# Thinning the cross-engine waits, nops and unused increments in the main edge loop's Tensor, Scalar and Vector streams

A Trainium2 kernel in raw Bass, reviewed for correctness before it was run.

## The reference

~~~python
import numpy as np
import jax
import jax.numpy as jnp
def _softmax(x, axis=-1):
    return jax.nn.softmax(x, axis=axis)
def _gelu(x):
    return jax.nn.gelu(x, approximate=True)
def _silu(x):
    return jax.nn.silu(x)
def _sigmoid(x):
    return jax.nn.sigmoid(x)
def _layernorm(x, axis=-1, eps=1e-05):
    m = jnp.mean(x, axis=axis, keepdims=True)
    v = jnp.var(x, axis=axis, keepdims=True)
    return (x - m) / jnp.sqrt(v + eps)
def _scatter_add(tgt, idx, src, axis=0):
    return tgt.at[idx].add(src)
def _segment_sum(src, seg, n):
    return jax.ops.segment_sum(src, seg, n)
kernel_name = 'mk_gnn_preln_d1_gnn_r8_450712'
def setup_inputs(seed: int=0):
    np.random.seed(seed)
    _w = jnp.asarray
    def _rec_inputs():
        import jax
        import jax.numpy as jnp
        _gk = jax.random.key(seed)
        x = -0.000202 + 1 * jax.random.normal(jax.random.fold_in(_gk, 1), (12500, 128), jnp.float32)
        src = jax.random.randint(jax.random.fold_in(_gk, 2), (200000,), 0, 12500, jnp.int32)
        dst = jnp.minimum((12500 * jax.random.uniform(jax.random.fold_in(_gk, 3), (200000,)) ** 2.0).astype(jnp.int32), 99999)
        _o = jnp.argsort(dst, stable=True)
        src = src[_o]
        dst = dst[_o]
        edge_attr_4 = -0.0005303 + 1.00001 * jax.random.normal(jax.random.fold_in(_gk, 12), (200000, 4), jnp.float32)
        edge_weight = jax.random.uniform(jax.random.fold_in(_gk, 13), (200000,), jnp.float32, 0.0, 5.99999)
        node_vec1 = jax.random.uniform(jax.random.fold_in(_gk, 14), (12500, 1), jnp.float32, 0.0, 1)
        return (x, src, dst, edge_attr_4, edge_weight, node_vec1)
    x, src, dst, edge_attr_4, edge_weight, node_vec1 = _rec_inputs()
    def _L0_gnn_setup():
        import jax, jax.numpy as jnp
        import numpy as np
        N_NODES = 6250
        N_EDGES = 62500
        MUL = 32
        NUM_RBF = 8
        CUTOFF = 6.0
        def _forward(node_input, node_attr, edge_sh_attr, edge_scalar_distances, edge_src, edge_dst, sc_ws, sc_wv, lin1_ws, lin1_wv, fc_w1, fc_w2, fc_w3, lin2_ws, lin2_wv, alpha_w):
            N = node_input.shape[0]
            dt = node_input.dtype
            d = edge_scalar_distances[:, None]
            freqs = jnp.arange(1, NUM_RBF + 1, dtype=dt) * (jnp.pi / CUTOFF)
            fd = d * freqs
            small = jnp.abs(fd) < 1e-06
            safe_fd = jnp.where(small, jnp.ones_like(fd), fd)
            rbf = jnp.where(small, jnp.ones_like(fd), jnp.sin(safe_fd) / safe_fd)
            cut = (d <= CUTOFF).astype(dt) * (0.5 * (jnp.cos(jnp.pi * d / CUTOFF) + 1.0))
            rbf = cut * rbf
            h = jax.nn.silu(rbf @ fc_w1 / jnp.sqrt(jnp.asarray(NUM_RBF, dt)))
            h = jax.nn.silu(h @ fc_w2 / jnp.sqrt(jnp.asarray(64.0, dt)))
            weight = h @ fc_w3 / jnp.sqrt(jnp.asarray(64.0, dt))
            w00, w01, w10, w11 = jnp.split(weight, 4, axis=1)
            x_s = node_input[:, :MUL]
            x_v = node_input[:, MUL:].reshape(N, MUL, 3)
            a = node_attr
            def fctp(xs, xv, ws, wv, n_in):
                inv = 1.0 / jnp.sqrt(jnp.asarray(n_in, dt))
                s = xs @ ws * a * inv
                v = jnp.einsum('nim,io->nom', xv, wv) * a[:, :, None] * inv
                return (s, v)
            sc_s, sc_v = fctp(x_s, x_v, sc_ws, sc_wv, MUL)
            l1_s, l1_v = fctp(x_s, x_v, lin1_ws, lin1_wv, MUL)
            gs = l1_s[edge_src]
            gv = l1_v[edge_src]
            sh0 = edge_sh_attr[:, 0:1]
            sh1 = edge_sh_attr[:, 1:4]
            o00 = w00 * gs * sh0
            o01 = w01[:, :, None] * gs[:, :, None] * sh1[:, None, :]
            o10 = w10[:, :, None] * gv * sh0[:, :, None]
            o11 = w11 * (jnp.einsum('ecm,em->ec', gv, sh1) / jnp.sqrt(jnp.asarray(3.0, dt)))
            msg_s = jnp.concatenate([o00, o11], axis=1)
            msg_v = jnp.concatenate([o01, o10], axis=1)
            cnt = jax.ops.segment_sum(jnp.ones((edge_dst.shape[0],), dt), edge_dst, num_segments=N)
            cnt = jnp.clip(cnt, 1.0)[:, None]
            agg_s = jax.ops.segment_sum(msg_s, edge_dst, num_segments=N) / cnt
            agg_v = jax.ops.segment_sum(msg_v, edge_dst, num_segments=N) / cnt[:, :, None]
            inv2 = 1.0 / jnp.sqrt(jnp.asarray(2 * MUL, dt))
            l2_s = agg_s @ lin2_ws * a * inv2
            l2_v = jnp.einsum('nim,io->nom', agg_v, lin2_wv) * a[:, :, None] * inv2
            alpha = jnp.tanh(agg_s @ alpha_w * a * inv2)
            out_s = sc_s + alpha * l2_s
            out_v = sc_v + alpha[:, :, None] * l2_v
            return jnp.concatenate([out_s, out_v.reshape(N, 3 * MUL)], axis=1)
        key = jax.random.key(seed)
        ks = jax.random.split(key, 16)
        f = jnp.float32
        return {'node_input': jax.random.normal(ks[0], (N_NODES, 4 * MUL), dtype=f), 'node_attr': jnp.ones((N_NODES, 1), dtype=f), 'edge_sh_attr': jax.random.normal(ks[1], (N_EDGES, 4), dtype=f), 'edge_scalar_distances': jax.random.uniform(ks[2], (N_EDGES,), dtype=f, minval=0.1, maxval=CUTOFF), 'edge_src': jax.random.randint(ks[3], (N_EDGES,), 0, N_NODES, dtype=jnp.int32), 'edge_dst': jax.random.randint(ks[4], (N_EDGES,), 0, N_NODES, dtype=jnp.int32), 'sc_ws': jax.random.normal(ks[5], (MUL, MUL), dtype=f), 'sc_wv': jax.random.normal(ks[6], (MUL, MUL), dtype=f), 'lin1_ws': jax.random.normal(ks[7], (MUL, MUL), dtype=f), 'lin1_wv': jax.random.normal(ks[8], (MUL, MUL), dtype=f), 'fc_w1': jax.random.normal(ks[9], (NUM_RBF, 64), dtype=f), 'fc_w2': jax.random.normal(ks[10], (64, 64), dtype=f), 'fc_w3': jax.random.normal(ks[11], (64, 4 * MUL), dtype=f), 'lin2_ws': jax.random.normal(ks[12], (2 * MUL, MUL), dtype=f), 'lin2_wv': jax.random.normal(ks[13], (2 * MUL, MUL), dtype=f), 'alpha_w': jax.random.normal(ks[14], (2 * MUL, 1), dtype=f) * 0.1}
    _L0_gnn_all = _L0_gnn_setup()
    _L0_gnn_in = {k: v for k, v in _L0_gnn_all.items() if k in ('sc_ws', 'sc_wv', 'lin1_ws', 'lin1_wv', 'fc_w1', 'fc_w2', 'fc_w3', 'lin2_ws', 'lin2_wv', 'alpha_w')}
    del _L0_gnn_all
    return {'x': x, 'src': src, 'dst': dst, 'edge_attr_4': edge_attr_4, 'edge_weight': edge_weight, 'node_vec1': node_vec1, 'L0_gnn_sc_ws': _L0_gnn_in['sc_ws'], 'L0_gnn_sc_wv': _L0_gnn_in['sc_wv'], 'L0_gnn_lin1_ws': _L0_gnn_in['lin1_ws'], 'L0_gnn_lin1_wv': _L0_gnn_in['lin1_wv'], 'L0_gnn_fc_w1': _L0_gnn_in['fc_w1'], 'L0_gnn_fc_w2': _L0_gnn_in['fc_w2'], 'L0_gnn_fc_w3': _L0_gnn_in['fc_w3'], 'L0_gnn_lin2_ws': _L0_gnn_in['lin2_ws'], 'L0_gnn_lin2_wv': _L0_gnn_in['lin2_wv'], 'L0_gnn_alpha_w': _L0_gnn_in['alpha_w']}
def reference(x, src, dst, edge_attr_4, edge_weight, node_vec1, L0_gnn_sc_ws, L0_gnn_sc_wv, L0_gnn_lin1_ws, L0_gnn_lin1_wv, L0_gnn_fc_w1, L0_gnn_fc_w2, L0_gnn_fc_w3, L0_gnn_lin2_ws, L0_gnn_lin2_wv, L0_gnn_alpha_w):
    import jax
    import jax.numpy as jnp
    def _L0_gnn_ref(node_input, node_attr, edge_sh_attr, edge_scalar_distances, edge_src, edge_dst, sc_ws, sc_wv, lin1_ws, lin1_wv, fc_w1, fc_w2, fc_w3, lin2_ws, lin2_wv, alpha_w):
        import jax, jax.numpy as jnp
        import numpy as np
        N_NODES = 6250
        N_EDGES = 62500
        MUL = 32
        NUM_RBF = 8
        CUTOFF = 6.0
        def _forward(node_input, node_attr, edge_sh_attr, edge_scalar_distances, edge_src, edge_dst, sc_ws, sc_wv, lin1_ws, lin1_wv, fc_w1, fc_w2, fc_w3, lin2_ws, lin2_wv, alpha_w):
            N = node_input.shape[0]
            dt = node_input.dtype
            d = edge_scalar_distances[:, None]
            freqs = jnp.arange(1, NUM_RBF + 1, dtype=dt) * (jnp.pi / CUTOFF)
            fd = d * freqs
            small = jnp.abs(fd) < 1e-06
            safe_fd = jnp.where(small, jnp.ones_like(fd), fd)
            rbf = jnp.where(small, jnp.ones_like(fd), jnp.sin(safe_fd) / safe_fd)
            cut = (d <= CUTOFF).astype(dt) * (0.5 * (jnp.cos(jnp.pi * d / CUTOFF) + 1.0))
            rbf = cut * rbf
            h = jax.nn.silu(rbf @ fc_w1 / jnp.sqrt(jnp.asarray(NUM_RBF, dt)))
            h = jax.nn.silu(h @ fc_w2 / jnp.sqrt(jnp.asarray(64.0, dt)))
            weight = h @ fc_w3 / jnp.sqrt(jnp.asarray(64.0, dt))
            w00, w01, w10, w11 = jnp.split(weight, 4, axis=1)
            x_s = node_input[:, :MUL]
            x_v = node_input[:, MUL:].reshape(N, MUL, 3)
            a = node_attr
            def fctp(xs, xv, ws, wv, n_in):
                inv = 1.0 / jnp.sqrt(jnp.asarray(n_in, dt))
                s = xs @ ws * a * inv
                v = jnp.einsum('nim,io->nom', xv, wv) * a[:, :, None] * inv
                return (s, v)
            sc_s, sc_v = fctp(x_s, x_v, sc_ws, sc_wv, MUL)
            l1_s, l1_v = fctp(x_s, x_v, lin1_ws, lin1_wv, MUL)
            gs = l1_s[edge_src]
            gv = l1_v[edge_src]
            sh0 = edge_sh_attr[:, 0:1]
            sh1 = edge_sh_attr[:, 1:4]
            o00 = w00 * gs * sh0
            o01 = w01[:, :, None] * gs[:, :, None] * sh1[:, None, :]
            o10 = w10[:, :, None] * gv * sh0[:, :, None]
            o11 = w11 * (jnp.einsum('ecm,em->ec', gv, sh1) / jnp.sqrt(jnp.asarray(3.0, dt)))
            msg_s = jnp.concatenate([o00, o11], axis=1)
            msg_v = jnp.concatenate([o01, o10], axis=1)
            cnt = jax.ops.segment_sum(jnp.ones((edge_dst.shape[0],), dt), edge_dst, num_segments=N)
            cnt = jnp.clip(cnt, 1.0)[:, None]
            agg_s = jax.ops.segment_sum(msg_s, edge_dst, num_segments=N) / cnt
            agg_v = jax.ops.segment_sum(msg_v, edge_dst, num_segments=N) / cnt[:, :, None]
            inv2 = 1.0 / jnp.sqrt(jnp.asarray(2 * MUL, dt))
            l2_s = agg_s @ lin2_ws * a * inv2
            l2_v = jnp.einsum('nim,io->nom', agg_v, lin2_wv) * a[:, :, None] * inv2
            alpha = jnp.tanh(agg_s @ alpha_w * a * inv2)
            out_s = sc_s + alpha * l2_s
            out_v = sc_v + alpha[:, :, None] * l2_v
            return jnp.concatenate([out_s, out_v.reshape(N, 3 * MUL)], axis=1)
        return _forward(node_input, node_attr, edge_sh_attr, edge_scalar_distances, edge_src, edge_dst, sc_ws, sc_wv, lin1_ws, lin1_wv, fc_w1, fc_w2, fc_w3, lin2_ws, lin2_wv, alpha_w)
    h = jnp.maximum(_layernorm(x, axis=-1), 0.0)
    x = x + _L0_gnn_ref(h, node_vec1, edge_attr_4, edge_weight, src, dst, L0_gnn_sc_ws, L0_gnn_sc_wv, L0_gnn_lin1_ws, L0_gnn_lin1_wv, L0_gnn_fc_w1, L0_gnn_fc_w2, L0_gnn_fc_w3, L0_gnn_lin2_ws, L0_gnn_lin2_wv, L0_gnn_alpha_w)
    return x
_drawn_inputs = setup_inputs
def setup_inputs(seed=0):
    import zlib
    import numpy as np
    out = dict(_drawn_inputs(seed))
    spreads = {}
    factors = {}
    for name, (base, spread) in spreads.items():
        noise = np.random.default_rng([zlib.crc32(name.encode()), seed]).standard_normal(out[name].shape)
        drawn = base * np.exp(spread * noise) if base else spread * noise
        out[name] = jnp.asarray(drawn.astype(out[name].dtype))
    for name, factor in factors.items():
        out[name] = (out[name] * factor).astype(out[name].dtype)
    return out
~~~

## The kernel before

This version passed the check below.

Parts that the change does not touch are left out, as marked.

~~~python
from contextlib import ExitStack
from dataclasses import dataclass
import numpy as np
import concourse.bass as bass
from concourse import mybir
F32 = mybir.dt.float32
I32 = mybir.dt.int32
ALU = mybir.AluOpType
ACT = mybir.ActivationFunctionType
AX_X = mybir.AxisListType.X
P = 128
NODES, DIM = 12500, 128
EDGES = 200000
MUL, RBF, HID = 32, 8, 64
CUTOFF = 6.0
EPS = 1e-5
TILES = 6
GROUP = TILES * P
SLOTS = 4
QUAD = SLOTS * GROUP
ITERS = EDGES // QUAD
assert EDGES - ITERS * QUAD <= GROUP
SEGS = 16
SEG = QUAD // SEGS
UNIT = 2 * SEG
UNITS = QUAD // (2 * UNIT)
EDGES_PAD = (ITERS + 2) * QUAD
GROUPS = (ITERS + 1) * SLOTS
OFFSET = [u * GROUP for u in range(SLOTS)]
PAIRS = TILES // 2
META = 5 * TILES
HALVES = 2
NEAR = P // HALVES
HALF_GROUP = GROUP // HALVES
assert HALF_GROUP == UNIT == PAIRS * P
NO_NODE = 1 << 20
RING = 3
NBLK = -(-NODES // P)
NB = 4
STEPS = NBLK // NB
REST = NBLK - STEPS * NB
REST_ROWS = [min(P, NODES - (STEPS * NB + j) * P) for j in range(REST)]
MSG = 8 * MUL
assert REST == 2 and NB == 4
assert STEPS % RING == 0 and (ITERS - 2 - STEPS) % RING == 0
ROUNDS = ((0, 17, 222), (17, 22, 249))
EARLY = ROUNDS[-1][1]
LATE0 = ROUNDS[0][2]
LOOPED = ITERS - 11
TAIL = NBLK - EARLY * NB
assert LOOPED * SLOTS < LATE0 and (LOOPED - STEPS) % RING == 0
ALPHA, COUNT, COLS = 0, DIM + 1, DIM + 2
LAST_ROWS = 112
assert PAIRS * LAST_ROWS >= EDGES - ITERS * QUAD and EDGES - ITERS * QUAD <= HALF_GROUP
WINDOW_STEPS = (9, 14, 19)
WIDEST_STEP = 20
SPAN = 4 * CUTOFF
TINY = 2e-5 / SPAN
FAR = 65536.0 / SPAN
ROUND = 1.5 * 2 ** 23
TURN = float(np.nextafter(np.float32(2 * np.pi), np.float32(0)))
# ... lines 62 to 73 left out
def turn_of(i):
    return Turn(i, i % RING, i // RING)
def turn_in(t, first, k):
    start = turn_of(first)
    return Turn(RING * t + first, start.phase, t + start.full).ahead(k)
def at_least(eng, sem, value):
    if not isinstance(value, int) or value > 0:
        eng.wait_ge(sem, value)
def gnn_kernel(nc, x, src, dst, sh, dist, node_vec, sc_ws, sc_wv, lin1_ws, lin1_wv,
               fc_w1, fc_w2, fc_w3, lin2_ws, lin2_wv, alpha_w, out):
    lin_table = nc.dram_tensor("lin_table", [NODES, DIM], F32, kind="Internal").ap()
    near_table = nc.dram_tensor("near_table", [GROUPS * P], F32, kind="Internal").ap()
    key_table = nc.dram_tensor("key_table", [GROUPS * GROUP], F32, kind="Internal").ap()
# ... lines 87 to 93 left out
    GB = len(group_blocks())
# ... lines 95 to 114 left out
    with ExitStack() as top:
        def sb(name, shape, dt=F32, ctx=top):
            return ctx.enter_context(nc.sbuf_tensor(name, shape, dt))
# ... lines 118 to 145 left out
        OB = 3
        lin_out = sb("lin_out", [P, OB, NB, DIM])
        lin_stored = [top.enter_context(nc.semaphore(f"lin_stored{b}")) for b in range(OB)]
        with ExitStack() as st:
            def s1(name, shape, dt=F32):
                return sb(name, shape, dt, st)
            def sem(name):
                return st.enter_context(nc.semaphore(name))
            XB, HB = 6, 3
# ... lines 155 to 191 left out
            psT = st.enter_context(nc.psum_tensor("psT", [P, 2, NB * P], F32))
            psN = st.enter_context(nc.psum_tensor("psN", [P, 2, NB, DIM], F32))
            psW = st.enter_context(nc.psum_tensor("psW", [P, 512], F32))
            psA = st.enter_context(nc.psum_tensor("psA", [P, 512], F32))
# ... lines 196 to 213 left out
            AGG = (NBLK + 1) * COLS
            PIECES = STEPS - 3
            WEIGHT_STEPS = STEPS - 5
# ... lines 217 to 221 left out
            with nc.Block() as block:
# ... lines 223 to 391 left out
                def _(dve):
# ... lines 393 to 473 left out
                    def near_turns():
                        dve.wait_ge(turns_spread, 1)
                        dve.tensor_scalar(near_end[:], psA[:, 2 * P:2 * P + 1], float(NEAR), None, ALU.mult).then_inc(place_step, 1)
                        dve.tensor_scalar(near_at[:], psA[:, 2 * P:2 * P + 1], -1.0, float(NEAR), ALU.add, ALU.mult).then_inc(place_step, 1)
                    for w in (w_lin1, w_sc_m, w1, w2, w_lin2, w3):
                        dve.memset(w[:], 0.0).then_inc(weights_zeroed, 1)
# ... lines 480 to 522 left out
        with ExitStack() as st:
# ... lines 524 to 526 left out
            def sem(name):
                sems.append(st.enter_context(nc.semaphore(name)))
# ... lines 529 to 563 left out
            ps_skip = st.enter_context(nc.psum_tensor("ps_skip", [P, NB * P], F32))
            ps_grown = ps_skip[:].rearrange("p (b c) -> p b c", c=DIM)
            ps_h1 = st.enter_context(nc.psum_tensor("ps_h1", [P, 512], F32))
            ps_h2 = st.enter_context(nc.psum_tensor("ps_h2", [P, 512], F32))
            ps_w = st.enter_context(nc.psum_tensor("ps_w", [P, 8 * P], F32))
            ps_near = st.enter_context(nc.psum_tensor("ps_near", [P, 512], F32))
            ps_sums = st.enter_context(nc.psum_tensor("ps_sums", [P, 512], F32))
            ps_meta = st.enter_context(nc.psum_tensor("ps_meta", [P, 512], F32))
            ps_k, ps_quot = ps_meta[:, SLOTS * META:SLOTS * META + SEG], ps_meta[:, 512 - SEG:]
            assert SLOTS * META + 2 * SEG <= 512
            def last_group(i):
                return isinstance(i, int) and i == ITERS
            def sums_bank(i):
# ... lines 577 to 605 left out
            x_landed, centered, rows_turned, hT_ready, sc_done, sc_scaled, skip_ready = (
                sem("x_landed"), sem("centered"), sem("rows_turned"), sem("hT_ready"), sem("sc_done"), sem("sc_scaled"), sem("skip_ready"))
            def w_part(i):
                return ps_w[:, 0:TILES * P].rearrange("p (t w c) -> p t w c", t=TILES, c=MUL)[:, :, i, :]
            def held(i):
# ... lines 611 to 617 left out
            def slot_tiles(s, u):
                return lin_g[:, u * TILES:(u + 1) * TILES]
            def loads(s):
                return 16 * (s.full + 1)
            def src_loads(s):
                return 16 * (s.full + (1 if s.phase else 0))
            def ps_slot(u):
                return ps_meta[:, u * META:(u + 1) * META]
            def ps_key(u):
                return ps_slot(u)[:, 4 * TILES:]
            def harm_col(t):
# ... lines 629 to 636 left out
            REST_X = 16 * REST
# ... lines 638 to 641 left out
            KEY_STEPS = HALVES
            NEAR_FIRST, NEAR_PER = GB + 3, 2
            NEAR_STEPS = [NEAR_FIRST + NEAR_PER * (b + 1) for b in range(GB)]
# ... lines 645 to 669 left out
            with nc.Fori(0, passes):
                nc.sync.sem_clear(range(sems[0].num, sems[0].num + len(sems)))
                nc.all_engine_barrier()
                with nc.Block() as block:
                    @block.sync
                    def _(sp):
                        def load_src(s):
                            sp.dma_start(by_halves(src_ix[:, s.phase]), src_rows(s.i)).then_inc(src_in[s.phase], 16)
                        def load_harm(s):
                            sp.dma_start(harm[:, s.phase].rearrange("p u (h k) -> p (u h) k", h=HALVES),
                                         sh[edges(s.i), :].rearrange("(u h p j) m -> p (u h) (j m)", u=SLOTS, h=HALVES, j=PAIRS)).then_inc(harm_in[s.phase], 16)
                        def load_key(s):
                            sp.dma_start(key_of[:, s.phase], key_table[edges(s.i)].rearrange("(u p t) -> p u t", u=SLOTS, t=TILES)).then_inc(key_in[s.phase], 16)
                        def load_near(s):
                            sp.dma_start(near_at_node[:, s.phase], near_table[bass.ds(s.i * (SLOTS * P), SLOTS * P)].rearrange("(u p) -> p u", p=P),
                                         allow_slow_non_contiguous=True).then_inc(near_in[s.phase], 16)
                        def load_dist(s):
                            part = dist[edges(s.i)].rearrange("(s c) -> s c", c=SEG)
                            sp.dma_start(dist_in[:, s.phase], part.unsqueeze(1).to_broadcast([SEGS, RBF, SEG])).then_inc(dist_landed[s.phase], 16)
                        def load_rest():
                            for b, rows in skip_rows(0):
# ... lines 691 to 734 left out
                        with sp.Fori(0, (ITERS - 2 - STEPS) // RING) as t:
                            for k in range(RING):
                                body(turn_in(t, 1 + STEPS, k), share=False)
                        sp.wait_ge(gathered[0], landed(turn_of(ITERS), 0))
                        sp.wait_ge(gathered[SLOTS - 1], landed(turn_of(ITERS - 1), SLOTS - 1))
                        sp.wait_ge(src_in[0], src_loads(turn_of(RING * (ITERS // RING))))
                        load_src(turn_of(0))
                        for c in range(RING):
                            last = turn_of(ITERS - (ITERS - c) % RING)
                            sp.wait_ge(src_in[c], src_loads(last) + (0 if c else 16))
                            sp.wait_ge(key_in[c], loads(last))
                            sp.wait_ge(harm_in[c], loads(last))
                            sp.wait_ge(near_in[c], loads(last))
                            sp.wait_ge(dist_landed[c], loads(turn_of(ITERS + 1 - (ITERS + 1 - c) % RING)))
                        sp.wait_ge(x_landed, REST_X + 16 * STEPS)
                    @block.gpsimd
                    def _(pool):
                        def gather(s, u, first=False):
                            if not first:
                                if u == 0:
                                    pool.wait_ge(src_in[s.phase], src_loads(s))
                                pool.wait_ge(near_ready, s.i * SLOTS + u - SLOTS + 1)
                                pool.nop(nofuse=True)
                            rows = slice(0, LAST_ROWS if isinstance(s.i, int) and s.i == ITERS else P)
                            tiles = range(TILES)[held(s.i)]
                            for k, t in enumerate(tiles):
                                if not first and k == 2:
                                    pool.wait_ge(sums_ready, s.i * SLOTS + u - SLOTS + 1)
                                    pool.nop(nofuse=True)
                                if not first and k == 4:
                                    pool.wait_ge(w_ready, s.i * SLOTS + u - 1)
                                    pool.nop(nofuse=True)
                                col = t % HALVES * PAIRS + t // HALVES
                                pool.indirect_dma_start(
                                    slot_tiles(s, u)[rows, t, :], None, lin_table,
                                    bass.IndirectOffsetOnAxis(ap=src_ix[rows, s.phase, u, col:col + 1], axis=0)).then_inc(gathered[u], 16)
                        for b in range(OB):
                            pool.wait_ge(lin_stored[b], 16 * (len(range(b, STEPS, OB)) + (REST if b == STEPS % OB else 0)))
                        for u in range(SLOTS):
                            gather(turn_of(0), u, first=True)
                        with pool.Fori(0, (ITERS - 2) // RING) as t:
                            for k in range(RING):
# ... lines 777 to 779 left out
                            gather(turn_of(ITERS - 1), u)
                        gather(turn_of(ITERS), 0)
                        for u in range(SLOTS):
                            pool.wait_ge(gathered[u], landed(turn_of(ITERS if u == 0 else ITERS - 1), u))
                        pool.dma_reset()
                    @block.tensor
                    def _(pe):
                        def layer1(i, k):
                            i, k = i + k // UNITS, k % UNITS
                            if k == 0:
                                pe.wait_ge(rbf_ready, i + 1)
                            at_least(pe, h1_ready, i * UNITS + k)
                            pe.nop(nofuse=True)
                            rows = slice(k * 4 * RBF, (k + 1) * 4 * RBF)
                            for part in range(2):
                                mm = pe.matmul(ps_h1[:, part * SEG:(part + 1) * SEG], w1[rows, 2 * k + part, :], rbf[rows, :],
                                               start=True, stop=True)
                            mm.then_inc(h1_done, 1)
                        def layer2(i, k):
                            i, k = i + k // UNITS, k % UNITS
                            pe.wait_ge(h1_ready, i * UNITS + k + 1)
                            at_least(pe, h2_ready, i * UNITS + k)
                            pe.nop(nofuse=True)
                            for lo in (0, HID):
                                mm = pe.matmul(ps_h2[lo:lo + HID, 0:UNIT], w2[lo:lo + HID, lo:lo + HID], h1[lo:lo + HID, k % 2, :], start=True, stop=True)
                            mm.then_inc(h2_done, 1)
                        def layer3(i, u):
                            i, u = i + u // SLOTS, u % SLOTS
                            pe.wait_ge(h2_ready, i * UNITS + u + 1)
                            at_least(pe, w_read, i * SLOTS + u)
                            cols = h2[:, u, :].rearrange("p (c j) -> p j c", j=PAIRS)
                            for j in range(PAIRS):
                                mm = pe.matmul(ps_w[:, 2 * j * P:(2 * j + 2) * P], cols[:, j, :], w3[:], start=True, stop=True)
                            mm.then_inc(w_ready, 1)
                        def near_layer(i, u):
                            n = i * SLOTS + u
                            pe.wait_ge(msg_ready, n + 1)
                            at_least(pe, near_copied, n)
                            pe.nop(nofuse=True)
                            for j in range(PAIRS):
                                for half in range(1 if isinstance(i, int) and i == ITERS else HALVES):
                                    t = j * HALVES + half
                                    mm = pe.matmul(ps_near[half * NEAR:(half + 1) * NEAR, 0:MSG + 1], onehot[:, u % 2, t, :], msg[:, u % 2, t, :],
                                                   start=(j == 0), stop=(j == PAIRS - 1))
                            mm.then_inc(near_ready, 1)
                        def segment_sum(i, u):
                            n = i * SLOTS + u
                            pe.wait_ge(near_copied, n + 1)
                            pe.wait_ge(far_ready, n + 1)
                            if not last_group(i):
                                at_least(pe, sumT_ready, n)
                                pe.wait_ge(agg_ready, n + 1)
                            pe.matmul(ps_l2(i)[:, COUNT:COLS], far_hot[:, u, :], near_sums[:, u % 2, MSG:], start=True, stop=True)
                            for c in range(2):
                                mm = pe.matmul(ps_sumT(i)[:, c * P:(c + 1) * P], near_sums[:, u % 2, c * P:(c + 1) * P], far_hot[:, u, :], start=True, stop=True)
                            mm.then_inc(sums_ready, 1)
                        def node_layer(i, u):
                            n = i * SLOTS + u
                            pe.wait_ge(sumT_ready, n + 1)
                            if not last_group(i):
                                pe.wait_ge(agg_ready, n + 1)
                            pe.matmul(ps_l2(i)[:, 0:1 + HID], sumT[:, u % 2, 0:P], w_lin2[:, 0, :], start=True, stop=True)
                            pe.matmul(ps_l2(i)[:, 1 + HID:COUNT], sumT[:, u % 2, P:], w_lin2[:, 1, 0:HID], start=True, stop=True).then_inc(l2_ready, 1)
                        def turn_rows(i):
                            pe.wait_ge(centered, i + 1)
                            at_least(pe, skip_ready, i)
                            for b, rows in skip_rows(i):
                                mm = pe.transpose(ps_skip[:, b * P:b * P + rows], rows_in[0:rows, b, :], ident[0:rows, 0:rows])
                            mm.then_inc(rows_turned, 1)
                        def skip_layer(i):
                            pe.wait_ge(hT_ready, i + 1)
                            for b, rows in skip_rows(i):
                                mm = pe.matmul(ps_skip[0:rows, b * P:(b + 1) * P], hT_in[:, b * P:b * P + rows], w_sc[:], start=True, stop=True)
                            mm.then_inc(sc_done, 1)
                        layer1(0, 0)
                        layer1(0, 1)
                        layer2(0, 0)
                        layer1(0, 2)
                        layer2(0, 1)
                        layer3(0, 0)
                        def body(i, share=False, last=False):
                            for u in range(SLOTS):
                                if share and u == 1:
                                    turn_rows(i)
                                layer3(i, u + 1)
                                near_layer(i, u)
                                if u > 0:
                                    node_layer(i, u - 1)
                                elif not isinstance(i, int) or i > 0:
                                    node_layer(i - 1, SLOTS - 1)
                                if not last or u + 3 <= SLOTS:
                                    layer1(i, u + 3)
                                if not last or u + 2 <= SLOTS:
                                    layer2(i, u + 2)
                                if last and u == SLOTS - 1:
                                    near_layer(ITERS, 0)
                                segment_sum(i, u)
                                if share and u == 1:
                                    skip_layer(i)
                        body(0, share=True)
# ... lines 880 to 888 left out
                    def _(act):
                        def distances(s):
                            act.wait_ge(dist_landed[s.phase], loads(s))
                            at_least(act, quot_ready, s.i)
                            act.activation(far[:], dist_in[:, s.phase], ACT.Abs, scale=float(1 / SPAN)).then_inc(far_step, 1)
                        def sines(i):
                            act.wait_ge(frac_ready, i + 1)
                            act.activation(frac[:], frac[:], ACT.Sin, scale=TURN).then_inc(sine_ready, 1)
                            act.wait_ge(sine_ready, i + 1)
                            act.activation(frac[:, 1, :], frac[:, 1, :], ACT.Square).then_inc(square_ready, 1)
                        def silu1(i, k):
                            i, k = i + k // UNITS, k % UNITS
                            act.wait_ge(h1_done, i * UNITS + k + 1)
                            at_least(act, h2_done, i * UNITS + k - 1)
                            act.activation(h1[:, k % 2, :], ps_h1[:, 0:UNIT], ACT.Silu,
                                           scale=float(RBF ** -0.5)).then_inc(h1_ready, 1)
                        def silu2(i, k):
                            i, k = i + k // UNITS, k % UNITS
                            act.wait_ge(h2_done, i * UNITS + k + 1)
                            at_least(act, w_ready, i * SLOTS - SLOTS + k + 1)
                            act.activation(h2[:, k, :], ps_h2[:, 0:UNIT], ACT.Silu,
                                           scale=float(HID ** -0.5)).then_inc(h2_ready, 1)
                        def scale_lin(s, u):
                            s, u = s.ahead(u // SLOTS), u % SLOTS
                            n = s.i * SLOTS + u
                            wait_rows(act, s, u)
                            act.wait_ge(harm_in[s.phase], loads(s))
                            at_least(act, w_s_ready, n - 1)
                            for j in range(TILES)[held(s.i)]:
                                last = act.activation(lin_sh0[:, u % 2, j, :], slot_tiles(s, u)[:, j, :], ACT.Copy,
                                                      scale=harm[:, s.phase, u, harm_col(j):harm_col(j) + 1])
                            last.then_inc(lin_sh0_ready, 1)
                        def copy_near(i, u):
                            n = i * SLOTS + u
                            act.wait_ge(near_ready, n + 1)
                            at_least(act, l2_ready, n - 1)
                            act.activation(near_sums[:, u % 2, :], ps_near[:, 0:MSG + 1], ACT.Copy).then_inc(near_copied, 1)
                        def copy_sums(i, u):
                            act.wait_ge(sums_ready, i * SLOTS + u + 1)
                            act.activation(sumT[:, u % 2, :], ps_sumT(i), ACT.Copy).then_inc(sumT_ready, 1)
                        def center(i):
                            act.wait_ge(x_landed, REST_X + 16 * i)
                            for b, rows in skip_rows(i):
                                last = act.activation(rows_in[0:rows, b, :], x_in[0:rows, b, :], ACT.Relu, bias=minus_mean[0:rows, bass.ds(skip_block(i, b), 1)])
                            last.then_inc(centered, 1)
                        def copy_rows(i):
                            act.wait_ge(rows_turned, i + 1)
                            blk, rows = skip_rows(i)[-1]
# ... lines 937 to 947 left out
                        def grow_early(n):
                            act.wait_ge(early_gain_set, round_of(n) + 1)
                            act.wait_ge(agg_ready, slot_of(n) + 1)
                            at_least(act, early_new_ready, n)
                            for j in range(NB):
                                blk = n * NB + j
# ... lines 954 to 967 left out
                        for u in range(2):
                            scale_lin(turn_of(0), u)
                        def body(s, share=False, last=False):
                            i = s.i
                            for u in range(SLOTS):
                                if u == 0:
                                    sines(i + 1)
                                if u == 1 and not last:
                                    distances(s.ahead(2))
                                copy_near(i, u)
                                if share and u == 1:
                                    copy_rows(i)
                                if share and u == 2:
                                    scale_sc(i)
                                if not last or u + 3 <= SLOTS:
                                    silu1(i, u + 3)
                                if not last or u + 2 <= SLOTS:
                                    silu2(i, u + 2)
                                if share and u == 0:
                                    center(i)
                                if last and u == SLOTS - 1:
# ... lines 989 to 1012 left out
                    def _(dve):
                        def advance():
                            dve.tensor_scalar(near_at[:], near_at[:], float(NEAR), None, ALU.add).then_inc(state_step, 1)
                            dve.wait_ge(state_step, 1)
                            dve.tensor_tensor(wrap[:], near_at[:], near_end[:], ALU.is_ge).then_inc(state_step, 1)
# ... lines 1018 to 1029 left out
                            for b in range(GB):
                                dve.tensor_tensor(near_node[:, b, :].rearrange("p (h r) -> p h r", h=HALVES),
                                                  iota1[:, 0:NEAR].unsqueeze(1).to_broadcast([P, HALVES, NEAR]),
                                                  near_lo[:, b, :].unsqueeze(2).to_broadcast([P, HALVES, NEAR]), ALU.add).then_inc(near_step, 1)
                            dve.wait_ge(near_step, GB)
                            dve.tensor_copy(near_node_i[:], near_node).then_inc(near_step, 1)
# ... lines 1036 to 1055 left out
                        def quotient(s):
                            i = s.i
                            at_least(dve, rbf_ready, i)
                            dve.wait_ge(far_step, 2 * i + 2)
                            dve.wait_ge(frac_ready, i + 1)
                            dve.reciprocal(ps_quot, far[:]).then_inc(recip_done, 1)
                            dve.wait_ge(recip_done, i + 1)
                            dve.scalar_tensor_tensor(out=ps_quot, in0=dist_in[:, s.phase], scalar=CUTOFF, in1=ps_quot,
                                                     op0=ALU.is_le, op1=ALU.mult).then_inc(quot_ready, 1)
                        dve.memset(msg[:, :, :, MSG:], 1.0).then_inc(agg_ready, 1)
                        advance()
                        keys(0)
                        def fractions(i):
# ... lines 1069 to 1071 left out
                            dve.tensor_scalar(ps_k, far[:], per_turn[:, 0:1], ROUND, ALU.mult, ALU.add).then_inc(k_ready, 1)
                            at_least(dve, rbf_ready, i)
                            dve.tensor_scalar(ps_quot, far[:], ROUND / 2, -ROUND / 2, ALU.add, ALU.add).then_inc(half_ready, 1)
                            dve.wait_ge(k_ready, 2 * i + 1)
                            dve.tensor_scalar(ps_k, ps_k, -ROUND, None, ALU.add).then_inc(k_ready, 1)
                            dve.wait_ge(half_ready, i + 1)
                            at_least(dve, square_ready, i)
                            dve.tensor_tensor(frac[:, 1, :], far[:], ps_quot, ALU.subtract)
                            dve.wait_ge(k_ready, 2 * i + 2)
                            dve.scalar_tensor_tensor(out=frac[:, 0, :], in0=far[:], scalar=per_turn[:, 0:1], in1=ps_k,
                                                     op0=ALU.mult, op1=ALU.subtract).then_inc(frac_ready, 1)
                        def basis(i):
                            dve.wait_ge(square_ready, i + 1)
                            dve.wait_ge(quot_ready, i + 1)
                            dve.scalar_tensor_tensor(out=ps_quot, in0=frac[:, 1, :], scalar=-1.0, in1=ps_quot,
                                                     op0=ALU.add, op1=ALU.mult).then_inc(cut_ready, 1)
                            at_least(dve, h1_done, i * UNITS)
                            dve.wait_ge(cut_ready, i + 1)
                            dve.tensor_tensor(rbf[:], frac[:, 0, :], ps_quot, ALU.mult).then_inc(rbf_ready, 1)
                        def products(s, u):
                            s, u = s.ahead(u // SLOTS), u % SLOTS
                            i = s.i
                            if u == 0:
                                dve.wait_ge(harm_in[s.phase], loads(s))
                                dve.wait_ge(key_in[s.phase], loads(s))
                                dve.wait_ge(near_in[s.phase], loads(s))
                            dve.tensor_copy(ps_slot(u)[:, 0:4 * TILES].rearrange("p (j h m) -> p j h m", j=PAIRS, h=HALVES),
                                            harm[:, s.phase, u].rearrange("p (h j m) -> p j h m", h=HALVES, j=PAIRS)).then_inc(harm_ready, 1)
                            dve.tensor_copy(ps_key(u), key_of[:, s.phase, u]).then_inc(meta_ready, 1)
                            wait_rows(dve, s, u)
                            h = held(i)
                            dve.wait_ge(harm_ready, i * SLOTS + u + 1)
                            dve.tensor_tensor(lin_sh[:, h], lin_v(s, u)[:, h], sh_vec(u)[:, h], ALU.mult).then_inc(lin_sh_ready, 1)
                        def columns(s, u):
                            s, u = s.ahead(u // SLOTS), u % SLOTS
                            i = s.i
                            n = i * SLOTS + u
                            h = held(i)
                            far = dve.tensor_scalar(far_hot[:, u, :], iota1[:], near_at_node[:, s.phase, u:u + 1], None, ALU.is_equal)
                            if isinstance(i, int) and i == ITERS:
                                far.then_inc(far_set, 1)
                                dve.wait_ge(far_set, 1)
                                far = dve.memset(far_hot[NEAR:, u, :], 0.0)
                            far.then_inc(far_ready, 1)
                            at_least(dve, near_ready, n - 1)
                            dve.wait_ge(meta_ready, n + 1)
                            dve.tensor_tensor(onehot[:, u % 2, h], iota1[:, 0:NEAR].unsqueeze(1).to_broadcast([P, TILES, NEAR])[:, h],
                                              ps_key(u).unsqueeze(2).to_broadcast([P, TILES, NEAR])[:, h], ALU.is_equal).then_inc(onehot_ready, 1)
                            dve.wait_ge(lin_sh_ready, n + 1)
                            dve.tensor_reduce(dot[:, h], lin_sh[:, h].rearrange("p t m c -> p t c m"), AX_X, ALU.add).then_inc(dot_ready, 1)
                        def late(s, u, sooner=None):
                            s, u = s.ahead(u // SLOTS), u % SLOTS
                            i = s.i
                            n = i * SLOTS + u
                            o00, o11, o01, o10 = message(u)
                            h = held(i)
                            scaled = lin_sh0[:, u % 2]
                            dve.wait_ge(w_ready, n + 1)
                            dve.wait_ge(lin_sh0_ready, n + 1)
                            dve.tensor_tensor(o10[:, h], scaled[:, h, MUL:].rearrange("p t (m c) -> p t m c", m=3), spread_m(w_part(2))[:, h],
                                              ALU.mult).then_inc(o10_ready, 1)
                            dve.tensor_tensor(o00[:, h], scaled[:, h, 0:MUL], w_part(0)[:, h], ALU.mult).then_inc(o00_ready, 1)
                            dve.tensor_tensor(w_s[:, h], w_part(1)[:, h], lin_s(s, u)[:, h], ALU.mult).then_inc(w_s_ready, 1)
                            dve.wait_ge(dot_ready, n + 1)
                            dve.scalar_tensor_tensor(out=o11[:, h], in0=dot[:, h], scalar=float(3 ** -0.5), in1=w_part(3)[:, h],
                                                     op0=ALU.mult, op1=ALU.mult).then_inc(w_read, 1)
                            if sooner:
                                accumulate(*sooner)
                            dve.wait_ge(w_s_ready, n + 1)
                            dve.tensor_tensor(o01[:, h], spread_m(w_s[:])[:, h], sh_vec(u)[:, h], ALU.mult).then_inc(msg_ready, 1)
                        def early_scales(r):
                            cols = round_blocks(r)
                            dve.tensor_scalar(early[:, 0, cols], sums_of[:, cols, COUNT], 1.0, None, ALU.max).then_inc(early_step, 1)
                            dve.wait_ge(early_step, 4 * r + 1)
# ... lines 1146 to 1154 left out
                        def add_early(n):
                            dve.wait_ge(early_grown_ready, n + 1)
                            at_least(dve, early_stored[n % 2], 16 * (n // 2))
                            for part in range(2):
                                last = dve.tensor_tensor(in_parts(early_new[n % 2])[part], by_parts(ps_grown)[part],
                                                         in_parts(skip_of[:, n * NB:(n + 1) * NB, :])[part], ALU.add)
                            last.then_inc(early_new_ready, 1)
                        def skip_sum(i):
                            dve.wait_ge(sc_scaled, i + 1)
                            if isinstance(i, int):
                                for b, rows in skip_rows(i):
                                    lo = skip_block(i, b) * DIM
# ... lines 1167 to 1171 left out
                        def accumulate(i, u):
                            n = i * SLOTS + u
                            g = i * SLOTS + OFFSET[u] // GROUP
                            blk = dve.value_load(blk_i[0:1, bass.ds(g, 1)], min_val=0, max_val=NBLK - 1)
                            dve.wait_ge(l2_ready, n + 1)
                            dve.wait_ge(agg_ready, n + 1)
                            if scales_in(i, u) is not None:
                                dve.wait_ge(early_step, 4 * scales_in(i, u) + 4)
                            if early_step_in(i, u) is not None:
                                dve.wait_ge(early_grown_ready, early_step_in(i, u) + 1)
                            for k, (part, added) in enumerate(((at_lo, lo_added), (at_hi, agg_ready))):
                                rows = agg[:, bass.ds(blk * COLS + k * COLS, COLS)]
                                dve.scalar_tensor_tensor(out=rows, in0=ps_l2(i), scalar=part[:, bass.ds(g, 1)],
# ... lines 1185 to 1197 left out
                        columns(turn_of(0), 1)
                        def body(s, share=False, last=False):
                            i = s.i
                            for u in range(SLOTS):
# ... lines 1202 to 1239 left out
        with ExitStack() as st:
            def s3(name, shape, dt=F32):
                return sb(name, shape, dt, st)
            def sem(name):
                return st.enter_context(nc.semaphore(name))
            OWN = NB - 1
# ... lines 1246 to 1259 left out
            LAST = STEPS - EARLY
# ... lines 1261 to 1319 left out
def kernel(x, src, dst, edge_attr_4, edge_weight, node_vec1, L0_gnn_sc_ws, L0_gnn_sc_wv, L0_gnn_lin1_ws, L0_gnn_lin1_wv,
# ... lines 1321 to 1335 left out
    for name, a in inputs.items():
        arrays[f"in_{name}"] = np.ascontiguousarray(a)
        args.append(nc.dram_tensor(f"in_{name}", arrays[f"in_{name}"].shape, mybir.dt.from_np(arrays[f"in_{name}"].dtype),
                                   kind="ExternalInput").ap())
    args.append(nc.dram_tensor("out_dram", (NODES, DIM), F32, kind="ExternalOutput").ap())
# ... lines 1341 to 1343 left out
~~~

## The change

The main loop makes its engines wait on many semaphores whose condition an earlier wait on the same engine, or a chain through another engine, already guarantees. The change drops those waits from `layer2`, `near_layer`, `segment_sum`, `node_layer`, `silu1`, `silu2`, `scale_lin` and `copy_near`, along with the nops beside them, the nop in `layer1` and three increments on the Vector engine. Explicit waits stay in the two opening `layer2` calls, the final `near_layer`, and the first slot of each turn in `scale_lin`. Arithmetic and buffers stay the same, and the engines spend less time on synchronization.

~~~diff
--- before.py
+++ after.py
@@ -788,19 +788,17 @@
                             i, k = i + k // UNITS, k % UNITS
                             if k == 0:
                                 pe.wait_ge(rbf_ready, i + 1)
                             at_least(pe, h1_ready, i * UNITS + k)
-                            pe.nop(nofuse=True)
                             rows = slice(k * 4 * RBF, (k + 1) * 4 * RBF)
                             for part in range(2):
                                 mm = pe.matmul(ps_h1[:, part * SEG:(part + 1) * SEG], w1[rows, 2 * k + part, :], rbf[rows, :],
                                                start=True, stop=True)
                             mm.then_inc(h1_done, 1)
-                        def layer2(i, k):
+                        def layer2(i, k, first=False):
                             i, k = i + k // UNITS, k % UNITS
-                            pe.wait_ge(h1_ready, i * UNITS + k + 1)
-                            at_least(pe, h2_ready, i * UNITS + k)
-                            pe.nop(nofuse=True)
+                            if first:
+                                pe.wait_ge(h1_ready, k + 1)
                             for lo in (0, HID):
                                 mm = pe.matmul(ps_h2[lo:lo + HID, 0:UNIT], w2[lo:lo + HID, lo:lo + HID], h1[lo:lo + HID, k % 2, :], start=True, stop=True)
                             mm.then_inc(h2_done, 1)
                         def layer3(i, u):
@@ -813,10 +811,10 @@
                             mm.then_inc(w_ready, 1)
                         def near_layer(i, u):
                             n = i * SLOTS + u
                             pe.wait_ge(msg_ready, n + 1)
-                            at_least(pe, near_copied, n)
-                            pe.nop(nofuse=True)
+                            if isinstance(i, int) and i == ITERS:
+                                pe.wait_ge(near_copied, n)
                             for j in range(PAIRS):
                                 for half in range(1 if isinstance(i, int) and i == ITERS else HALVES):
                                     t = j * HALVES + half
                                     mm = pe.matmul(ps_near[half * NEAR:(half + 1) * NEAR, 0:MSG + 1], onehot[:, u % 2, t, :], msg[:, u % 2, t, :],
@@ -824,21 +822,17 @@
                             mm.then_inc(near_ready, 1)
                         def segment_sum(i, u):
                             n = i * SLOTS + u
                             pe.wait_ge(near_copied, n + 1)
-                            pe.wait_ge(far_ready, n + 1)
                             if not last_group(i):
-                                at_least(pe, sumT_ready, n)
                                 pe.wait_ge(agg_ready, n + 1)
                             pe.matmul(ps_l2(i)[:, COUNT:COLS], far_hot[:, u, :], near_sums[:, u % 2, MSG:], start=True, stop=True)
                             for c in range(2):
                                 mm = pe.matmul(ps_sumT(i)[:, c * P:(c + 1) * P], near_sums[:, u % 2, c * P:(c + 1) * P], far_hot[:, u, :], start=True, stop=True)
                             mm.then_inc(sums_ready, 1)
                         def node_layer(i, u):
                             n = i * SLOTS + u
                             pe.wait_ge(sumT_ready, n + 1)
-                            if not last_group(i):
-                                pe.wait_ge(agg_ready, n + 1)
                             pe.matmul(ps_l2(i)[:, 0:1 + HID], sumT[:, u % 2, 0:P], w_lin2[:, 0, :], start=True, stop=True)
                             pe.matmul(ps_l2(i)[:, 1 + HID:COUNT], sumT[:, u % 2, P:], w_lin2[:, 1, 0:HID], start=True, stop=True).then_inc(l2_ready, 1)
                         def turn_rows(i):
                             pe.wait_ge(centered, i + 1)
@@ -852,11 +846,11 @@
                                 mm = pe.matmul(ps_skip[0:rows, b * P:(b + 1) * P], hT_in[:, b * P:b * P + rows], w_sc[:], start=True, stop=True)
                             mm.then_inc(sc_done, 1)
                         layer1(0, 0)
                         layer1(0, 1)
-                        layer2(0, 0)
+                        layer2(0, 0, first=True)
                         layer1(0, 2)
-                        layer2(0, 1)
+                        layer2(0, 1, first=True)
                         layer3(0, 0)
                         def body(i, share=False, last=False):
                             for u in range(SLOTS):
                                 if share and u == 1:
@@ -898,31 +892,28 @@
                             act.activation(frac[:, 1, :], frac[:, 1, :], ACT.Square).then_inc(square_ready, 1)
                         def silu1(i, k):
                             i, k = i + k // UNITS, k % UNITS
                             act.wait_ge(h1_done, i * UNITS + k + 1)
-                            at_least(act, h2_done, i * UNITS + k - 1)
                             act.activation(h1[:, k % 2, :], ps_h1[:, 0:UNIT], ACT.Silu,
                                            scale=float(RBF ** -0.5)).then_inc(h1_ready, 1)
                         def silu2(i, k):
                             i, k = i + k // UNITS, k % UNITS
                             act.wait_ge(h2_done, i * UNITS + k + 1)
-                            at_least(act, w_ready, i * SLOTS - SLOTS + k + 1)
                             act.activation(h2[:, k, :], ps_h2[:, 0:UNIT], ACT.Silu,
                                            scale=float(HID ** -0.5)).then_inc(h2_ready, 1)
                         def scale_lin(s, u):
                             s, u = s.ahead(u // SLOTS), u % SLOTS
                             n = s.i * SLOTS + u
                             wait_rows(act, s, u)
-                            act.wait_ge(harm_in[s.phase], loads(s))
-                            at_least(act, w_s_ready, n - 1)
+                            if u == 0:
+                                act.wait_ge(harm_in[s.phase], loads(s))
                             for j in range(TILES)[held(s.i)]:
                                 last = act.activation(lin_sh0[:, u % 2, j, :], slot_tiles(s, u)[:, j, :], ACT.Copy,
                                                       scale=harm[:, s.phase, u, harm_col(j):harm_col(j) + 1])
                             last.then_inc(lin_sh0_ready, 1)
                         def copy_near(i, u):
                             n = i * SLOTS + u
                             act.wait_ge(near_ready, n + 1)
-                            at_least(act, l2_ready, n - 1)
                             act.activation(near_sums[:, u % 2, :], ps_near[:, 0:MSG + 1], ACT.Copy).then_inc(near_copied, 1)
                         def copy_sums(i, u):
                             act.wait_ge(sums_ready, i * SLOTS + u + 1)
                             act.activation(sumT[:, u % 2, :], ps_sumT(i), ACT.Copy).then_inc(sumT_ready, 1)
@@ -1115,9 +1106,9 @@
                             far.then_inc(far_ready, 1)
                             at_least(dve, near_ready, n - 1)
                             dve.wait_ge(meta_ready, n + 1)
                             dve.tensor_tensor(onehot[:, u % 2, h], iota1[:, 0:NEAR].unsqueeze(1).to_broadcast([P, TILES, NEAR])[:, h],
-                                              ps_key(u).unsqueeze(2).to_broadcast([P, TILES, NEAR])[:, h], ALU.is_equal).then_inc(onehot_ready, 1)
+                                              ps_key(u).unsqueeze(2).to_broadcast([P, TILES, NEAR])[:, h], ALU.is_equal)
                             dve.wait_ge(lin_sh_ready, n + 1)
                             dve.tensor_reduce(dot[:, h], lin_sh[:, h].rearrange("p t m c -> p t c m"), AX_X, ALU.add).then_inc(dot_ready, 1)
                         def late(s, u, sooner=None):
                             s, u = s.ahead(u // SLOTS), u % SLOTS
@@ -1128,10 +1119,10 @@
                             scaled = lin_sh0[:, u % 2]
                             dve.wait_ge(w_ready, n + 1)
                             dve.wait_ge(lin_sh0_ready, n + 1)
                             dve.tensor_tensor(o10[:, h], scaled[:, h, MUL:].rearrange("p t (m c) -> p t m c", m=3), spread_m(w_part(2))[:, h],
-                                              ALU.mult).then_inc(o10_ready, 1)
-                            dve.tensor_tensor(o00[:, h], scaled[:, h, 0:MUL], w_part(0)[:, h], ALU.mult).then_inc(o00_ready, 1)
+                                              ALU.mult)
+                            dve.tensor_tensor(o00[:, h], scaled[:, h, 0:MUL], w_part(0)[:, h], ALU.mult)
                             dve.tensor_tensor(w_s[:, h], w_part(1)[:, h], lin_s(s, u)[:, h], ALU.mult).then_inc(w_s_ready, 1)
                             dve.wait_ge(dot_ready, n + 1)
                             dve.scalar_tensor_tensor(out=o11[:, h], in0=dot[:, h], scalar=float(3 ** -0.5), in1=w_part(3)[:, h],
                                                      op0=ALU.mult, op1=ALU.mult).then_inc(w_read, 1)
~~~

## The check

The check is the build for the chip, then a run in the instruction-level simulator with its race detector on. The run must end, and the outputs must be finite and agree with the reference within bounds. The ways it can end:

A. it passes
B. a data race: two accesses to the same memory (SBUF, PSUM or DRAM) that nothing orders, a PSUM bank conflict among them
C. a semaphore race: a wait that different increments can meet, or an increment or clear that is not ordered with a wait and can change what the wait sees
D. deadlock or hang: instructions wait on each other for ever, whether the build finds the cycle, the simulator stops, or the run times out
E. NaN or inf turns up in an output or on the way
F. wrong values: finite, but they differ from the reference by more than the check allows
G. a read of memory that was never written or still holds another tile's data, or an access out of bounds
H. the build refuses the kernel: no space, an operand or instruction that the hardware rules do not allow, or a check of the builder such as low-precision accumulation
I. the chip stops the program with an error

## The review, before the run

Sizes: GROUP = 768, QUAD = 3072, SEG = 192, UNIT = 384, so UNITS = SLOTS = 4. Below, m = 4i+k numbers the units and n = 4i+u numbers the slots. Existing code already relies on in-order completion within an engine, since only the `last` or `mm` of a run increments. A wait on such an increment therefore covers all earlier compute on the signalling engine, though not the DMAs it issued.

**`layer2`, buffer h1 (RAW).** In the body, `layer1(i, u + 3)` waits `h1_ready` ≥ 4i+u+3, which is what `layer2(i, u + 2)` needs. In the last body at u=2 there is no `layer1`. There `layer3(i, 3)` waits `h2_ready` ≥ 4i+4, and that increment's `silu2(i, 3)` follows `silu1(i, 4)` on ACT. Safe.

**`layer2`, bank ps_h2 (WAR), steady state.** Unit m overwrites what `silu2` of m-1 reads, so it needs `h2_ready` ≥ m. `layer3(i, u + 1)` runs just before and waits for 4i+u+2 = m. Safe, including u=3.

**`layer2`, bank ps_h2, prologue.** The order is `layer1(0, 0)`, `layer1(0, 1)`, `layer2(0, 0, first=True)`, `layer1(0, 2)`, `layer2(0, 1, first=True)`, `layer3(0, 0)`. The old `layer2(0, 1)` waited `h2_ready` ≥ 1. The new one waits only `h1_ready` ≥ 2, which `layer1(0, 2)` had already awaited. The first `h2_ready` wait on PE is now in `layer3(0, 0)`, after the overwrite.

`silu2(0, 0)` reads `ps_h2[:, 0:UNIT]` and `layer2(0, 1)` writes the same columns. They are ordered only if ACT issues `silu2(0, 0)` before `silu1(0, 1)`. ACT's opening is not shown. Its body issues `silu1(i, u+3)` then `silu2(i, u+2)`, and PE's opening has the same one-unit lead. The natural opening is therefore `silu1(0,0)`, `silu1(0,1)`, `silu2(0,0)`, `silu1(0,2)`, `silu2(0,1)`. In that order, `h1_ready` = 2 says nothing about `silu2(0, 0)`. The Trainium skill's PSUM page also makes a TensorE write against a ScalarE read in one bank and quadrant a collision. This place deserves the least trust.

**`near_layer`, ps_near.** `segment_sum` of n-1 waits `near_copied` ≥ n earlier on PE. The final `near_layer(ITERS, 0)` runs before `segment_sum(i, 3)` and keeps its own wait. Safe.

**`segment_sum`.** `far_ready` is covered by `near_layer`'s `msg_ready` ≥ n+1, because `columns` precedes `late` on DVE; the onehot read already relied on that. `sumT_ready` ≥ n is what the preceding `node_layer` of n-1 waits for. Safe.

**`node_layer`.** The same `agg_ready` ≥ n+1 was awaited by `segment_sum` of n. Safe.

**`silu1`, h1 slot m%2.** It needs `layer2` of m-2. `silu2` of m-2 precedes it on ACT with `h2_done` ≥ m-1. Safe in the body, and in the expected opening.

**`silu2`, h2 slot.** It needs `layer3` of m-4. It waits `h2_done` ≥ m+1, and `layer2` of m follows that `layer3` on PE. Safe.

**`scale_lin`.** One `harm_in` wait at u=0 covers the turn's later slots on ACT. The prologue starts two slots ahead, so `scale_lin` of n follows `copy_near` of n-2. That wait reaches `late` of n-2 through `near_ready` and `msg_ready`, so lin_sh0 is free. Safe.

**`copy_near`, near_sums.** `near_layer` of n follows `segment_sum` of n-2 on PE, including at ITERS. Safe.

**Dropped increments.** No visible wait uses `onehot_ready`, `o10_ready` or `o00_ready`. The later `msg_ready` covers those writes. A hidden wait would hang, but nothing suggests one.

**Nops.** `layer3` already had two waits without a nop, so their removal looks like a speed matter only.

Shapes, dtypes, allocation and numerics are unchanged. The prologue overlap is a missing order whatever the simulated timing gives, so an ordering-based detector should report it.

Chances: A 30%, B 60%, C 2%, D 3%, E 1%, F 2%, G 1%, H 1%, I 0%.

Forecast: B

## The result

The version failed with a data race.

~~~text
PsumBankConflict: PSUM bank conflict (core 0): Activation READ(ps_h2) and the earlier PE WRITE(ps_h2) both use PSUM bank 2, partitions 0-31, and nothing orders them: the earlier instruction is PE instruction #212 and engine Activation is only synchronized with PE instructions through #209. Two engines may not access one 2048-byte PSUM bank within the same 32-partition quadrant at the same time, reads included and whether or not their bytes overlap (here partitions 0-63 on PE and 0-127 on Activation): the bank is one single-ported RAM per partition and the hardware does not arbitrate. On trn2 the NEFF runs to completion and NRT reports TRAINIUM_NC_ERROR_TYPE_PSUM_COLLISION (NRT_EXEC_COMPLETED_WITH_ERR, code 1004), a colliding read can return corrupted data and a colliding Activation or DVE write is mostly dropped; measured for every pairing of a PE write, an Activation read or write and a DVE read or write in one block, clean across quadrants and across banks. Order the two with a semaphore wait, or put them on different banks. (neuron-cc's scheduler fences such pairs, in a pass concourse does not run; Tile serializes the accesses to each PSUM bank.)
Prior Instruction I-2180 :  PE Matmult wait:S[h1_ready]>=2 out=[dt.float32@ps_h2_set:[[512, 64], [1, 384]]] in=[dt.float32@h1_set+384:[[768, 64], [1, 384]], dt.float32@w2_set:[[128, 64], [1, 64]]] start_tensor_calc=True stop_tensor_calc=True tile_size=(64, 64) tile_position=(0, 0) 
Current Instruction I-2690 : ACT Activation wait:S[h2_done]>=1 out=[dt.float32@h2_set:[[1536, 128], [1, 384]]] in=[dt.float32@ps_h2_set:[[512, 128], [1, 384]], 0, 0.125, 0] func=ActivationFunctionType.Silu  update:S[h2_ready]++1
~~~

## The repair

A later version passed the same check. Against the failing version:

~~~diff
--- before.py
+++ after.py
@@ -792,18 +792,19 @@
                             rows = slice(k * 4 * RBF, (k + 1) * 4 * RBF)
                             for part in range(2):
                                 mm = pe.matmul(ps_h1[:, part * SEG:(part + 1) * SEG], w1[rows, 2 * k + part, :], rbf[rows, :],
                                                start=True, stop=True)
                             mm.then_inc(h1_done, 1)
                         def layer2(i, k, first=False):
                             i, k = i + k // UNITS, k % UNITS
                             if first:
                                 pe.wait_ge(h1_ready, k + 1)
+                                at_least(pe, h2_ready, k)
                             for lo in (0, HID):
                                 mm = pe.matmul(ps_h2[lo:lo + HID, 0:UNIT], w2[lo:lo + HID, lo:lo + HID], h1[lo:lo + HID, k % 2, :], start=True, stop=True)
                             mm.then_inc(h2_done, 1)
                         def layer3(i, u):
                             i, u = i + u // SLOTS, u % SLOTS
                             pe.wait_ge(h2_ready, i * UNITS + u + 1)
                             at_least(pe, w_read, i * SLOTS + u)
                             cols = h2[:, u, :].rearrange("p (c j) -> p j c", j=PAIRS)
                             for j in range(PAIRS):
~~~

## Why

The fault is in the Tensor engine's opening, before the main loop. The change removed `at_least(pe, h2_ready, i * UNITS + k)` from `layer2` and kept only `pe.wait_ge(h1_ready, k + 1)` under `if first:`. The removed wait held a new write of `ps_h2` back until the Scalar engine had read the previous unit out of it.

In the steady state another line does the same job. `body` calls `layer3(i, u + 1)` before `layer2(i, u + 2)`. That `layer3` waits for `h2_ready` of 4i+u+2, which is exactly the index of the unit that `layer2` is about to write.

The opening has a different order: `layer2(0, 0, first=True)`, `layer1(0, 2)`, `layer2(0, 1, first=True)`, `layer3(0, 0)`. The first `h2_ready` wait now comes after the second write of `ps_h2`.

The tool's two instructions can be counted out.

- The PE matmul waits for `h1_ready` of 2, reads `h1_set+384` and has tile position (0, 0). This is the `lo = 0` matmul of `layer2(0, 1)`, because slot `k % 2` = 1 starts 384 elements in.
- The Activation waits for `h2_done` of 1, writes `h2_set` at offset 0 and has scale 0.125, which is `HID ** -0.5`. This is `silu2(0, 0)`.
- `layer1(0, 2)` emits two matmuls. If they are #210 and #211, then #209 is the last matmul of `layer2(0, 0)`, the one that increments `h2_done`. This fits "only synchronized with PE instructions through #209" and #212 as the racing write.

Nothing orders the two in either direction. `silu2(0, 0)` needs only `layer2(0, 0)`. `layer2(0, 1)` needs only `silu1(0, 1)`, through `h1_ready` of 2.

The Scalar engine's opening is among the lines left out, but the report bears on its order. If `silu2(0, 0)` stood before `silu1(0, 1)`, in-order completion would make `h1_ready` of 2 cover the read. The report therefore implies that `silu2(0, 0)` comes after `silu1(0, 1)`.

The hazard is more than shared bank use. Both instructions use the same columns, `0:UNIT`, and the report lists the PE write as the earlier one. `silu2(0, 0)` could thus take unit 1's values in place of unit 0's.

The repair adds `at_least(pe, h2_ready, k)` under `if first:`. For k = 0 it emits nothing. For k = 1 it waits for `h2_ready` of 1, the increment made by `silu2(0, 0)`, before either matmul of `layer2(0, 1)` writes.

No cycle arises, because `silu2(0, 0)` waits for `layer2(0, 0)`, which is earlier in PE's order. The line restores the old condition for i = 0, so it cures the fault and does not merely quiet the checker.

The repaired version leaves every other deletion in place and passes. The waits removed from `near_layer`, `segment_sum`, `node_layer`, `silu1`, `silu2`, `scale_lin` and `copy_near`, the removed nops and the three dropped increments had nothing to do with this failure.

The evidence does not settle whether the failing version would also have produced wrong numbers, since the report shown names only the missing order.

## On a chip

Yes, harm is possible on a chip. The Trainium skill's PSUM page says that a TensorE write and a ScalarE read that meet in one bank and quadrant are not arbitrated: the run ends with status 1004 and the read mostly returns wrong data. By the code, if the write lands wholly first, `silu2(0, 0)` reads unit 1's values for unit 0; whether the chip's timing would give either was not run.

## The review in hindsight

The forecast was right, and the review named the exact pair of instructions. The step that decided it was to check the removed `h2_ready` wait of `layer2` twice, once in `body` and once in the opening. In the steady state it found the cover, "`layer3(i, u + 1)` runs just before and waits for 4i+u+2 = m". It then listed the opening calls and saw that "The first `h2_ready` wait on PE is now in `layer3(0, 0)`, after the overwrite."

The Scalar engine's opening was not visible. The review inferred its order from the one-unit lead of `silu1` over `silu2` in `body` and stated the condition on which the race depended. The report agrees with that inference.

The repair supports the remaining findings too. The other removed waits, nops and increments stayed out of a version that passed.

## What to carry to other kernels

When a wait is removed because an earlier wait on the same engine implies it, find that earlier wait separately in the prologue, the steady body and the last trip. A software-pipelined prologue may issue the same calls in another order, so the covering wait can come after the access it should protect, as `layer3(0, 0)` came after `layer2(0, 1)` here. A single-buffered PSUM bank needs both directions checked: that the data is ready to read, and that the last reader is done before the next write.
